# A change to a kernel

A Trainium2 kernel in Tile for eight cores. Each change is traced through the code before it is run; then its result is given, and at the end why.

## The inputs

From the reference program:

~~~python
kernel_name = 'mk_seq_postln_d1_jaxref_r4_5dc73c'
_drawn_inputs = setup_float32
def setup_float32(seed: int=0):
    np.random.seed(seed)
    _w = jnp.asarray
    def _L0_attn_setup():
        import jax, jax.numpy as jnp
        import numpy as np
        B, L, D = (8, 1024, 256)
        key = jax.random.key(0)
        k1, k2, k3, k4, k5 = jax.random.split(key, 5)
        s = 1.0 / np.sqrt(D)
        return {'x': jax.random.normal(k1, (B, L, D), dtype=jnp.float32), 'Wg': jax.random.uniform(k2, (1, D), dtype=jnp.float32, minval=-s, maxval=s), 'bg': jax.random.uniform(k3, (1,), dtype=jnp.float32, minval=-s, maxval=s), 'Wout': jax.random.uniform(k4, (D, D), dtype=jnp.float32, minval=-s, maxval=s), 'bout': jax.random.uniform(k5, (D,), dtype=jnp.float32, minval=-s, maxval=s)}
    _L0_attn_in = _L0_attn_setup()
    def _L0_ffn_setup():
        import jax, jax.numpy as jnp
        import numpy as np
        DIM = 256
        def _reference_tuple_inner(x, W_r, W_k, W_v, mu_r, mu_k):
            B, T, C = x.shape
            x_prev = jnp.concatenate([jnp.zeros((B, 1, C), x.dtype), x[:, :-1, :]], axis=1)
            xr = mu_r * x + (1.0 - mu_r) * x_prev
            xk = mu_k * x + (1.0 - mu_k) * x_prev
            r = jax.nn.sigmoid(jnp.einsum('btc,dc->btd', xr, W_r))
            k = jnp.einsum('btc,dc->btd', xk, W_k)
            k_act = jnp.square(jax.nn.relu(k))
            out = r * jnp.einsum('btc,dc->btd', k_act, W_v)
            new_state = x[:, -1, :]
            return (out, new_state)
        key = jax.random.key(0)
        ks = jax.random.split(key, 6)
        B, T, C = (8, 512, DIM)
        x = jax.random.normal(ks[0], (B, T, C), dtype=jnp.float32)
        s = 1.0 / np.sqrt(C)
        W_r = jax.random.uniform(ks[1], (C, C), jnp.float32, -s, s)
        W_k = jax.random.uniform(ks[2], (C, C), jnp.float32, -s, s)
        W_v = jax.random.uniform(ks[3], (C, C), jnp.float32, -s, s)
        mu_r = jax.random.uniform(ks[4], (C,), jnp.float32)
        mu_k = jax.random.uniform(ks[5], (C,), jnp.float32)
        return {'x': x, 'W_r': W_r, 'W_k': W_k, 'W_v': W_v, 'mu_r': mu_r, 'mu_k': mu_k}
    _L0_ffn_in = _L0_ffn_setup()
    _d = {'L0_attn_x': _L0_attn_in['x'], 'L0_attn_Wg': _L0_attn_in['Wg'], 'L0_attn_bg': _L0_attn_in['bg'], 'L0_attn_Wout': _L0_attn_in['Wout'], 'L0_attn_bout': _L0_attn_in['bout'], 'L0_ffn_W_r': _L0_ffn_in['W_r'], 'L0_ffn_W_k': _L0_ffn_in['W_k'], 'L0_ffn_W_v': _L0_ffn_in['W_v'], 'L0_ffn_mu_r': _L0_ffn_in['mu_r'], 'L0_ffn_mu_k': _L0_ffn_in['mu_k']}
    _x0 = _d['L0_attn_x']
    _d['L0_attn_x'] = jax.random.normal(jax.random.fold_in(jax.random.key(0), 1), (2, 2048, 256), dtype=_x0.dtype)
    del _x0
    return _d
def setup_float32(seed=0):
    import zlib
    import numpy as np
    out = dict(_drawn_inputs(seed))
    spreads = {}
    factors = {'L0_ffn_W_r': 3.084, 'L0_ffn_mu_r': 6.452}
    for name, (base, spread) in spreads.items():
        noise = np.random.default_rng([zlib.crc32(name.encode()), seed]).standard_normal(out[name].shape)
        drawn = base * np.exp(spread * noise) if base else spread * noise
        out[name] = jnp.asarray(drawn.astype(out[name].dtype))
    for name, factor in factors.items():
        out[name] = (out[name] * factor).astype(out[name].dtype)
    return out
def setup_inputs():
    return {k: jnp.asarray(v).astype(jnp.bfloat16) for k, v in setup_float32(0).items()}
~~~

## The kernel

This version passes the check below.

~~~python
from contextlib import ExitStack
from concourse import bass, mybir
from concourse.libnrt import (
    PhysicalAddress,
    get_dma_mask_from_physical,
    logical_to_physical_core_id,
)
from concourse.masks import make_identity
BF = mybir.dt.bfloat16
F32 = mybir.dt.float32
ACT = mybir.ActivationFunctionType
OP = mybir.AluOpType
POOL = mybir.EngineType.Pool
SP = mybir.EngineType.SP
NODE = 128
P = 128
T = 512
C = 256
NT = 4
EPS = 1e-5
N_WARM = 4
def input_shard_spec():
    return {"L0_attn_x": ("core_a", ("core_b", "hbm"), None)}
def _phys(node_id_4):
    return [logical_to_physical_core_id(lg, node_id_4, trn_type="TRN2") for lg in range(NODE)]
def _mask(src, dst, taken, n):
    free = get_dma_mask_from_physical(src, dst) & ~taken
    es = [e for e in range(16) if free >> e & 1][:n]
    assert len(es) == n
    return sum(1 << e for e in es)
def kernel(tc, ins, outs):
    nc = tc.nc
    x = ins["L0_attn_x"]
    out = outs[0]
    n_arms = NODE if _phys(0) == _phys(1) else 4 * NODE
    H = T // 2
    with ExitStack() as es:
        cst = es.enter_context(tc.sbuf_pool(name="cst", bufs=1))
        sb = es.enter_context(tc.sbuf_pool(name="sb", bufs=1))
        wk = es.enter_context(tc.sbuf_pool(name="wk", bufs=8))
        ps = es.enter_context(tc.psum_pool(name="ps", bufs=1))
        es.enter_context(
            tc.manual_schedule(
                engines={
                    mybir.EngineType.PE,
                    mybir.EngineType.Activation,
                    mybir.EngineType.DVE,
                    mybir.EngineType.Pool,
                }
            )
        )
        def bank(shape, dt, name, at):
            return ps.tile(shape, dt, name=name, tag=at)
        rcvE = sb.tile([7, C], BF, name="rcvE")
        rcvP = sb.tile([6, 2], F32, name="rcvP")
        rcvX = sb.tile([1, C], BF, name="rcvX")
        dumE = sb.tile([1, 6, C], BF, name="dumE")
        dumP = sb.tile([6, 2], F32, name="dumP")
        dumX = sb.tile([1, C], BF, name="dumX")
        gat = [sb.tile([P, 8, C], BF, name=f"gat{j}") for j in range(NT)]
        o = [sb.tile([P, C], BF, name=f"o{j}") for j in range(NT)]
        xn = sb.tile([P, NT, C], BF, name="xn")
        xv = x[0].rearrange("(j p) c -> p j c", p=P)
        for i in range(2):
            nc.sync.dma_start(out=xn[:, 2 * i : 2 * i + 2, :], in_=xv[:, 2 * i : 2 * i + 2, :])
        wg = cst.tile([P, 2], BF, name="wg")
        bg = cst.tile([P, 1], BF, name="bg")
        wnat = {}
        mus = {}
        def load_w(k):
            w = cst.tile([P, 2, C], BF, name="n_" + k)
            nc.sync.dma_start(out=w[:], in_=ins[k].rearrange("(h p) c -> p h c", p=P))
            wnat[k] = w
        def load_mu(k):
            m = cst.tile([P, 2], BF, name="b_" + k)
            nc.sync.dma_start(out=m[:], in_=ins[k].rearrange("(h p) -> p h", p=P))
            mus[k] = m
        load_w("L0_attn_Wout")
        load_w("L0_ffn_W_k")
        load_mu("L0_ffn_mu_k")
        load_mu("L0_ffn_mu_r")
        load_w("L0_ffn_W_r")
        load_w("L0_ffn_W_v")
        warm = cst.tile([P, T], BF, name="warm")
        nc.vector.memset(warm[:], 0.0)
        scr = cst.tile([P, 1], F32, name="scr")
        nc.scalar.activation(scr[:], warm[:, 0:1], ACT.Sigmoid)
        nc.gpsimd.dma_start(out=wg[:], in_=ins["L0_attn_Wg"][0].rearrange("(h p) -> p h", p=P))
        nc.gpsimd.dma_start(out=bg[:], in_=ins["L0_attn_bg"][None, :].broadcast_to([P, 1]))
        imp = cst.tile([P, H], BF, name="imp")
        nc.vector.memset(imp[:, P:H], 0.0)
        make_identity(nc, imp[:, 0:P])
        ident = imp[:, 0:P]
        nc.vector.memset(rcvE[:], 0.0)
        nc.vector.memset(rcvP[:], 1.0)
        nc.vector.memset(rcvX[:], 0.0)
        ones = cst.tile([1, P], BF, name="ones")
        nc.vector.memset(ones[:], 1.0)
        cAc = sb.tile([7, T], BF, name="cAc")
        nc.vector.memset(cAc[:], 1.0)
        mhalf = cst.tile([P, 2], F32, name="mhalf")
        nc.vector.memset(mhalf[:], -0.5)
        wps = bank([P, T], F32, "wps", "w")
        def warm_pe(t, n, w=T):
            for _ in range(n):
                nc.tensor.matmul(t[:, 0:w], warm[:, 0:P], warm[:, 0:w], start=True, stop=True)
        warm_pe(wps, N_WARM)
        with tc.collective(
            replica_groups=[list(range(8))],
            shared_outs=[t[:] for t in (rcvE, rcvP, rcvX, dumE, dumP, dumX, *gat)],
            sems=4 + 2 * NT,
        ) as cc:
            semE, semP, semX = cc.sems[0:3]
            semL = cc.sems[3]
            semG = cc.sems[4:]
            def arms(engines):
                for arm in tc.SwitchCoreId(engines, n=n_arms):
                    phys = _phys(arm.node_id_4 & 1)
                    r = arm.logical % 8
                    yield phys, arm.logical - r, r
            def send(phys, src, dst, out_ap, in_ap, sem, mask):
                pa = PhysicalAddress.from_phys(phys[dst])
                cc.remote_dma(
                    out_ap, in_ap, remote_sem=sem, local_sem=semL, pid=pa.pnc, routing_id=pa.rid, dma_engine_mask=mask
                )
            nc.sync.dma_start(out=rcvE[6:7, :], in_=ins["L0_attn_bout"][None, :])
            xT = sb.tile([P, 2, T], BF, name="xT")
            wgb = cst.tile([P, 2, P], BF, name="wgb")
            fbg = cst.tile([P, 2], F32, name="fbg")
            for h in range(2):
                nc.gpsimd.tensor_copy(wgb[:, h, :], wg[:, h : h + 1].broadcast_to([P, P]))
            nc.gpsimd.tensor_scalar(fbg[:, 1:2], bg[:], -1.0, None, OP.mult)
            nc.gpsimd.tensor_copy(fbg[:, 0:1], bg[:])
            m12 = {}
            def mu_split(mk):
                mc = cst.tile([P, 2], F32, name="mc_" + mk)
                md = cst.tile([P, 2], F32, name="md_" + mk)
                nc.gpsimd.tensor_copy(mc[:], mus[mk][:])
                nc.gpsimd.tensor_scalar(md[:], mc[:], -1.0, 1.0, OP.mult, OP.add)
                m12[mk] = (mc, md)
            mu_split("L0_ffn_mu_k")
            mu_split("L0_ffn_mu_r")
            for t in range(2):
                for h in range(2):
                    pt = bank([P, H], BF, f"pt{t}{h}", f"y{2 * t + h}")
                    for i in range(2):
                        nc.tensor.transpose(pt[:, i * P : (i + 1) * P], xn[:, 2 * t + i, h * P : (h + 1) * P], ident)
                    cp = nc.scalar.copy if h == 0 else nc.vector.tensor_copy
                    cp(xT[:, h, t * H : (t + 1) * H], pt[:])
            def w_transpose(k, at, between=None):
                pt = bank([P, 2, C], BF, "wpt" + k, at)
                for i in range(2):
                    for q in range(2):
                        nc.tensor.transpose(pt[:, i, q * P : (q + 1) * P], wnat[k][:, q, i * P : (i + 1) * P], ident)
                    if i == 0 and between is not None:
                        between()
                return pt
            a = sb.tile([P, T], F32, name="a")
            g = sb.tile([P, NT], F32, name="g")
            def gate(t):
                z = bank([P, H], F32, f"z{t}", f"r{1 + t}")
                for h in range(2):
                    nc.tensor.matmul(z[:], wgb[:, h, :], xT[:, h, t * H : (t + 1) * H], start=h == 0, stop=h == 1)
                nc.scalar.activation(a[:, t * H : (t + 1) * H], z[:], ACT.Sigmoid, bias=fbg[:, 1:2], scale=-1.0)
            wop = w_transpose("L0_attn_Wout", "r0", lambda: gate(0))
            woT = cst.tile([P, 2, C], BF, name="woT")
            nc.vector.tensor_copy(woT[:], wop[:])
            zc = bank([P, NT], F32, "zc", "w")
            for j in range(NT):
                for h in range(2):
                    nc.tensor.matmul(
                        zc[:, j : j + 1], xT[:, h, j * P : (j + 1) * P], wg[:, h : h + 1], start=h == 0, stop=h == 1
                    )
            nc.scalar.activation(g[:], zc[:], ACT.Sigmoid, bias=fbg[:, 0:1])
            gate(1)
            gimp = {}
            for j in (1, 3):
                gimp[j] = cst.tile([P, P], F32, name=f"gimp{j}")
                nc.gpsimd.tensor_tensor(gimp[j][:], ident, g[:, j : j + 1].broadcast_to([P, P]), OP.mult)
            A = [sb.tile([P, H if j % 2 == 0 else P], BF, name=f"A{j}") for j in range(NT)]
            for j in range(NT):
                lo = j * P
                n = A[j].shape[1]
                nc.vector.tensor_tensor_scan(A[j][:], a[:, lo : lo + n], gimp[j][:] if j in gimp else imp[:, 0:n], 0.0, OP.mult, OP.add)
            xw = sb.tile([P, NT, C], BF, name="xw")
            for j in range(NT):
                xp = bank([P, C], F32, f"xp{j}", f"r{j}" if j < 3 else "w")
                for h in range(2):
                    nc.tensor.matmul(xp[:], xT[:, h, j * P : (j + 1) * P], woT[:, h, :], start=h == 0, stop=h == 1)
                if j in gimp:
                    nc.scalar.copy(xw[:, j, :], xp[:])
                else:
                    nc.scalar.mul(xw[:, j, :], xp[:], g[:, j : j + 1])
            y = [bank([P, C], F32, f"y{j}", f"y{j}") for j in range(NT)]
            def acc(j, lhsT, rhs, start=False):
                nc.tensor.matmul(y[j][:], lhsT, rhs, start=start, stop=True, skip_group_check=True)
            def dec(i, j):
                off = (j - i) * P
                return A[i][:, off : off + P]
            sc = sb.tile([1, 2, 6], BF, name="sc")
            nc.gpsimd.tensor_copy(sc[:, 0, :], a[0:1, 0:1].broadcast_to([1, 6]))
            pa = sb.tile([1, 1], F32, name="pa")
            cb = sb.tile([1, 1], F32, name="cb")
            nc.gpsimd.tensor_tensor(pa[:], a[0:1, 0:1], a[0:1, H : H + 1], OP.mult)
            nc.gpsimd.tensor_tensor(
                sc[:, 1, :], pa[:].broadcast_to([1, 6]), A[0][0:1, H - 1 : H].broadcast_to([1, 6]), OP.mult
            )
            nc.gpsimd.tensor_tensor(cb[:], a[0:1, H : H + 1], A[2][0:1, H - 1 : H], OP.mult)
            def resid(j):
                acc(j, ident, xn[:, j, :], start=True)
            resid(0)
            ewA = bank([1, C], F32, "ewA", "r0")
            nc.tensor.matmul(ewA[:], A[0][:, H - 1 : H], xw[:, 0, :], start=True, stop=False)
            nc.tensor.matmul(ewA[:], A[1][:, P - 1 : P], xw[:, 1, :], start=False, stop=True)
            payEA = sb.tile([1, C], BF, name="payEA")
            nc.scalar.mul(payEA[:], ewA[:], cb[:])
            bc = bank([6, T], F32, "bc", "r1")
            nc.tensor.matmul(bc[:, 0:H], sc[:, 0, :], A[0][0:1, :], start=True, stop=True)
            nc.tensor.matmul(bc[:, H:T], sc[:, 1, :], A[2][0:1, :], start=True, stop=True)
            pp = sb.tile([6, 1], F32, name="pp")
            nc.vector.tensor_copy(pp[:], bc[:, T - 1 : T])
            ew = bank([1, C], F32, "ew", "r2")
            nc.tensor.matmul(ew[:], A[2][:, H - 1 : H], xw[:, 2, :], start=True, stop=False)
            nc.tensor.matmul(ew[:], A[3][:, P - 1 : P], xw[:, 3, :], start=False, stop=True)
            payEB = sb.tile([1, C], BF, name="payEB")
            nc.scalar.copy(payEB[:], ew[:])
            payA = sb.tile([1, C], BF, name="payA")
            nc.scalar.mul(payA[:], ewA[:], a[0:1, H : H + 1])
            wkp = w_transpose("L0_ffn_W_k", "w")
            resid(1)
            acc(0, dec(0, 0), xw[:, 0, :])
            acc(1, dec(0, 1), xw[:, 0, :])
            acc(1, dec(1, 1), xw[:, 1, :])
            resid(2)
            acc(2, dec(2, 2), xw[:, 2, :])
            for phys, base, r in arms([POOL]):
                s, me = r % 4, base + r
                b4 = base + r - s
                taken = 0
                for d in (1, 2):
                    dst = b4 + (s + d) % 4
                    m = _mask(phys[me], phys[dst], taken, 1)
                    taken |= m
                    tgt = rcvP if s + d < 4 else dumP
                    n = 4 if d == 1 else 2
                    send(phys, me, dst, tgt[6 - n : 6, d - 1 : d], pp[0:n, :], semP, m)
                masks = []
                for d in (1, 2, 3):
                    dst = b4 + (s + d) % 4
                    masks.append(_mask(phys[me], phys[dst], taken, 1))
                    taken |= masks[-1]
                for half, pay in enumerate((payEA, payEB)):
                    for d in (1, 2, 3):
                        row = 2 * (d - 1) + half
                        tgt = rcvE[row : row + 1, :] if s + d < 4 else dumE[0:1, row, :]
                        send(phys, me, b4 + (s + d) % 4, tgt, pay[:], semE, masks[d - 1])
            wk1 = cst.tile([P, 2, C], BF, name="wk1")
            wk2 = cst.tile([P, 2, C], BF, name="wk2")
            wr1 = cst.tile([P, 2, C], BF, name="wr1")
            wr2 = cst.tile([P, 2, C], BF, name="wr2")
            wvT = cst.tile([P, 2, C], BF, name="wvT")
            def evac_k1(i):
                nc.vector.tensor_scalar(wk1[:, i, :], wkp[:, i, :], m12["L0_ffn_mu_k"][0][:, i : i + 1], None, OP.mult)
            evac_k1(0)
            nc.scalar.mul(wk1[:, 1, :], wkp[:, 1, :], m12["L0_ffn_mu_k"][0][:, 1:2])
            for i in range(2):
                nc.scalar.mul(wk2[:, i, :], wkp[:, i, :], m12["L0_ffn_mu_k"][1][:, i : i + 1])
            wrp = w_transpose("L0_ffn_W_r", "r2")
            for m, w in enumerate((wr1, wr2)):
                for i in range(2):
                    nc.scalar.mul(w[:, i, :], wrp[:, i, :], m12["L0_ffn_mu_r"][m][:, i : i + 1])
            cc.wait_inc(semP, 2, acquire=[rcvP[:], dumP[:]])
            for lo in (0, H):
                nc.vector.tensor_scalar(
                    cAc[0:6, lo : lo + H], bc[:, lo : lo + H], rcvP[:, 0:1], rcvP[:, 1:2], OP.mult, OP.mult
                )
            cc.wait_inc(semE, 6, acquire=[rcvE[:], dumE[:]])
            def corr(j):
                acc(j, cAc[:, j * P : (j + 1) * P], rcvE[:])
            corr(0)
            corr(1)
            acc(2, A[2][0:1, 0:P], payA[:])
            corr(2)
            resid(3)
            for i in (2, 3):
                acc(3, dec(i, 3), xw[:, i, :])
            acc(3, A[2][0:1, P:H], payA[:])
            corr(3)
            wvp = w_transpose("L0_ffn_W_v", "w")
            nc.scalar.copy(wvT[:], wvp[:])
            wps2 = bank([P, T], F32, "wps2", "r0")
            warm_pe(wps2, 3)
            x1 = sb.tile([P, NT, C], BF, name="x1")
            x1T = sb.tile([P, 2, T + 2], BF, name="x1T")
            st1 = {}
            def bn1(j):
                st = wk.tile([P, 6], F32, name="st")
                nc.vector.bn_stats(st[:], y[j][:])
                st1[j] = st
            def ag1(j):
                mv = wk.tile([P, 2], F32, name="mv")
                nc.vector.bn_aggr(mv[:], st1[j][:])
                st1[j] = mv
            def ve1(j):
                mv = st1[j]
                ve = wk.tile([P, 1], F32, name="ve")
                rs = wk.tile([P, 1], F32, name="rs")
                nc.vector.tensor_scalar(ve[:], mv[:, 1:2], EPS, None, OP.add)
                nc.gpsimd.tensor_tensor(rs[:], ve[:], mhalf[:, 0:1], OP.pow)
                st1[j] = (mv[:, 0:1], rs[:])
            def norm1(j):
                m, rs = st1[j]
                nc.vector.tensor_scalar(x1[:, j, :], y[j][:], m, rs, OP.subtract, OP.mult)
            pts = {}
            def tr1(j, cp):
                pts[j] = bank([P, 2, P], BF, "x1pt", ("r2", "r0", "r1", "r2")[j])
                for h in range(2):
                    nc.tensor.transpose(pts[j][:, h, :], x1[:, j, h * P : (h + 1) * P], ident)
                if cp is not None:
                    ev1(j, cp)
            def ev1(j, cp):
                cp(x1T[:, :, 2 + j * P : 2 + (j + 1) * P], pts[j][:])
            def send_x():
                for phys, base, r in arms([POOL]):
                    s, me = r % 4, base + r
                    dst = base + r - s + (s + 1) % 4
                    tgt = rcvX if s < 3 else dumX
                    send(phys, me, dst, tgt[:], x1[P - 1 : P, 3, :], semX, _mask(phys[me], phys[dst], 0, 1))
            hps = []
            def halo():
                cc.wait_inc(semX, 1, acquire=[rcvX[:], dumX[:]])
                hp = bank([P, 2], F32, "hp", "y2")
                for h in range(2):
                    nc.tensor.matmul(hp[:, h : h + 1], rcvX[:, h * P : (h + 1) * P], ones[:, 0:1], start=True, stop=True)
                hps.append(hp)
            def ev_halo():
                nc.vector.tensor_copy(x1T[:, :, 1:2], hps[0][:])
            kps, rps, kas, rgs, vps, st2, y2s = {}, {}, {}, {}, {}, {}, {}
            where = {0: ("y1", "w"), 1: ("y0", "r0"), 2: ("y3", "r1"), 3: ("y0", "r0")}
            where_v = {1: "y2", 2: "r2", 3: "y3", 0: "r1"}
            def mm_k(j, parts=(0, 1), kr=(0, 1)):
                srcs = [[x1T[:, h, 2 - p + j * P : 2 - p + (j + 1) * P] for h in range(2)] for p in range(2)]
                if 0 in parts and 0 in kr:
                    kps[j] = bank([P, 2, P], F32, "kp", where[j][0])
                    rps[j] = bank([P, C], F32, "rp", where[j][1])
                def mm(out_, lhsT, rhs, first):
                    nc.tensor.matmul(out_, lhsT, rhs, start=first, stop=True, skip_group_check=True)
                for p in parts if 0 in kr else ():
                    for q in range(2):
                        for h in range(2):
                            w = (wk1, wk2)[p]
                            mm(kps[j][:, q, :], w[:, h, q * P : (q + 1) * P], srcs[p][h], p == 0 and q == 0 and h == 0)
                for p in parts if 1 in kr else ():
                    for h in range(2):
                        mm(rps[j][:], srcs[p][h], (wr1, wr2)[p][:, h, :], p == 0 and h == 0)
            def dve_k(j):
                kr = wk.tile([P, 2, P], BF, name="kr")
                ka = wk.tile([P, 2, P], BF, name="ka")
                nc.scalar.activation(kr[:], kps[j][:], ACT.Relu)
                nc.vector.tensor_tensor(ka[:], kr[:], kr[:], OP.mult)
                kas[j] = ka
            def act_k(j):
                kr = wk.tile([P, 2, P], BF, name="kr")
                ka = wk.tile([P, 2, P], BF, name="ka")
                nc.scalar.activation(kr[:], kps[j][:], ACT.Relu)
                nc.scalar.activation(ka[:], kr[:], ACT.Square)
                kas[j] = ka
            def act_r(j):
                rg = wk.tile([P, C], F32, name="rg")
                nc.scalar.activation(rg[:], rps[j][:], ACT.Sigmoid)
                rgs[j] = rg
            def mm_v(j):
                vp = bank([P, C], F32, "vp", where_v[j])
                for q in range(2):
                    nc.tensor.matmul(vp[:], kas[j][:, q, :], wvT[:, q, :], start=q == 0, stop=q == 1)
                vps[j] = vp
            def dve_y1(j):
                rv = wk.tile([P, C], BF, name="rv")
                nc.vector.tensor_tensor(rv[:], vps[j][:], rgs[j][:], OP.mult)
                y2s[j] = rv
            def dve_add(j):
                y2 = wk.tile([P, C], BF, name="y2")
                nc.vector.tensor_tensor(y2[:], y2s[j][:], x1[:, j, :], OP.add)
                y2s[j] = y2
            def dve_bn(j):
                st = wk.tile([P, 6], F32, name="st")
                nc.vector.bn_stats(st[:], y2s[j][:])
                st2[j] = st
            def dve_ag(j):
                mv = wk.tile([P, 2], F32, name="mv")
                nc.vector.bn_aggr(mv[:], st2[j][:])
                st2[j] = mv
            def dve_ve(j, act=False):
                mv = st2[j]
                ve = wk.tile([P, 1], F32, name="ve")
                rs = wk.tile([P, 1], F32, name="rs")
                nm = None
                nc.vector.tensor_scalar(ve[:], mv[:, 1:2], EPS, None, OP.add)
                nc.gpsimd.tensor_tensor(rs[:], ve[:], mhalf[:, 0:1], OP.pow)
                if act:
                    mn = wk.tile([P, 1], F32, name="mn")
                    nm = wk.tile([P, 1], F32, name="nm")
                    nc.vector.tensor_scalar(mn[:], mv[:, 0:1], -1.0, None, OP.mult)
                    nc.gpsimd.tensor_tensor(nm[:], mn[:], rs[:], OP.mult)
                st2[j] = (mv, rs, nm)
            def add_sum(j):
                y2 = wk.tile([P, C], BF, name="y2")
                sm = wk.tile([P, 1], F32, name="sm")
                nc.vector.tensor_tensor_reduce(
                    out=y2[:], in0=y2s[j][:], in1=x1[:, j, :], scale=1.0, scalar=0.0, op0=OP.add, op1=OP.add, accum_out=sm[:]
                )
                y2s[j] = y2
                st2[j] = sm
            def neg_mean(j):
                mn = wk.tile([P, 1], F32, name="mn")
                nc.vector.tensor_scalar(mn[:], st2[j][:], -1.0 / C, None, OP.mult)
                st2[j] = mn
            def act_dev(j):
                sq = wk.tile([P, C], BF, name="sq")
                ss = wk.tile([P, 1], F32, name="ss")
                nc.scalar.activation(sq[:], y2s[j][:], ACT.Square, bias=st2[j][:], accum_out=ss[:])
                st2[j] = (st2[j], ss)
            def var_eps(j):
                mn, ss = st2[j]
                ve = wk.tile([P, 1], F32, name="ve")
                rs = wk.tile([P, 1], F32, name="rs")
                nc.vector.tensor_scalar(ve[:], ss[:], 1.0 / C, EPS, OP.mult, OP.add)
                nc.gpsimd.tensor_tensor(rs[:], ve[:], mhalf[:, 0:1], OP.pow)
                st2[j] = (mn, rs)
            def norm2m(j):
                mn, rs = st2[j]
                nc.vector.tensor_scalar(o[j][:], y2s[j][:], mn[:], rs[:], OP.add, OP.mult)
            def norm2(j):
                mv, rs, nm = st2[j]
                if nm is None:
                    nc.vector.tensor_scalar(o[j][:], y2s[j][:], mv[:, 0:1], rs[:], OP.subtract, OP.mult)
                else:
                    nc.scalar.activation(o[j][:], y2s[j][:], ACT.Identity, bias=nm[:], scale=rs[:])
            outv = out.rearrange("b (s j p) c -> j p (b s) c", s=4, j=NT, p=P)
            def store_own(j, eng):
                eng.dma_start(out=outv[j, :, 0, :], in_=o[j][:])
            HP = P // 2
            PIECES = {j: ((semG[2 * j], 0, HP), (semG[2 * j + 1], HP, P)) for j in range(NT)}
            def send_o(*tiles):
                for phys, base, r in arms([POOL]):
                    me = base + r
                    if r:
                        for j, (sem, lo, hi) in ((j, piece) for j in tiles for piece in PIECES[j]):
                            send(
                                phys, me, base, gat[j][lo:hi, r, :], o[j][lo:hi, :], sem,
                                get_dma_mask_from_physical(phys[me], phys[base]),
                            )
            ca, cv = nc.scalar.copy, nc.vector.tensor_copy
            bn1(0)
            ag1(0)
            bn1(1)
            ve1(0)
            ag1(1)
            ve1(1)
            bn1(2)
            norm1(0)
            tr1(0, ca)
            ag1(2)
            norm1(1)
            tr1(1, ca)
            ve1(2)
            bn1(3)
            ag1(3)
            ve1(3)
            mm_k(0, (0,))
            mm_k(1, kr=(0,))
            norm1(2)
            tr1(2, None)
            norm1(3)
            dve_k(1)
            ev1(2, ca)
            mm_k(1, kr=(1,))
            act_r(1)
            tr1(3, ca)
            send_x()
            mm_v(1)
            mm_k(2, kr=(0,))
            act_k(2)
            dve_y1(1)
            dve_add(1)
            mm_k(2, kr=(1,))
            act_r(2)
            dve_bn(1)
            dve_ag(1)
            mm_k(3, kr=(0,))
            act_k(3)
            mm_v(2)
            dve_ve(1)
            halo()
            mm_k(3, kr=(1,))
            act_r(3)
            dve_y1(2)
            ev_halo()
            mm_v(3)
            mm_k(0, (1,), kr=(0,))
            act_k(0)
            norm2(1)
            send_o(1)
            dve_add(2)
            dve_bn(2)
            mm_k(0, (1,), kr=(1,))
            act_r(0)
            mm_v(0)
            dve_y1(3)
            dve_ag(2)
            dve_ve(2)
            add_sum(3)
            neg_mean(3)
            act_dev(3)
            norm2(2)
            send_o(2)
            dve_y1(0)
            var_eps(3)
            dve_add(0)
            dve_bn(0)
            norm2m(3)
            send_o(3)
            dve_ag(0)
            dve_ve(0)
            norm2(0)
            send_o(0)
            store_own(3, nc.gpsimd)
            store_own(0, nc.gpsimd)
            for phys, base, r in arms([POOL, SP]):
                if r == 0:
                    total = sum(get_dma_mask_from_physical(phys[base + q], phys[base]).bit_count() for q in range(1, 8))
                    for j in (1, 2, 3, 0):
                        if j in (1, 2):
                            store_own(j, nc.sync)
                        for sem, lo, hi in PIECES[j]:
                            cc.wait_inc(sem, total, acquire=[gat[j][lo:hi]])
                            nc.sync.dma_start(out=outv[j, lo:hi, 1:8, :], in_=gat[j][lo:hi, 1:8, :])
                nloc = 9
                if r:
                    per = get_dma_mask_from_physical(phys[base + r], phys[base]).bit_count()
                    nloc += per * sum(len(v) for v in PIECES.values())
                cc.wait_inc(
                    semL, nloc, block_collective=True,
                    acquire_for_writing=[pp[:], payEA[:], payEB[:], x1[:], *(t[:] for t in o)],
                )
~~~

## The check

Each version is built for the chip and then run in the instruction-level simulator with its race detector on. The run must end, and the outputs must be finite and agree with the reference within bounds. A version can fail by a data race, a semaphore race, a deadlock, NaN or inf, wrong values, a read of memory that it has not written, or a refusal by the build. The simulator fills memory that was never written with NaN and refuses most reads of bytes that still belong to an earlier tile. Tile gives a tile its slot at its first write; tiles of one tag take their slots in the order in which the code first writes them, while other ready work may be reordered; a deadlock over slots is found when the kernel is built. The race detector takes semaphore waits and drains, with what follows from them, as order. Queue order serves between TensorE's matmuls and transposes, except in the row-tile case below; on another engine it does not order a compute instruction's write after an earlier compute instruction's read, whatever the distance. It also counts as data races, when nothing orders them, two engines on one PSUM bank and 32-partition quadrant, reads included; two matmuls from different row tiles of one tiling mode into one bank and quadrant; and two Pool instructions in which different Q7 cores both read or both write the same 16 partitions, the cores being counted from each operand's start partition. A wait on an engine's compute instruction covers its earlier compute instructions. Most reads of SBUF or PSUM bytes last written under another tensor's name are refused, padding included.

## Change 1, to the kernel above

~~~diff
--- before.py
+++ after.py
@@ -303,10 +303,8 @@
                 st1[j] = mv
             def ve1(j):
                 mv = st1[j]
-                ve = wk.tile([P, 1], F32, name="ve")
                 rs = wk.tile([P, 1], F32, name="rs")
-                nc.vector.tensor_scalar(ve[:], mv[:, 1:2], EPS, None, OP.add)
-                nc.gpsimd.tensor_tensor(rs[:], ve[:], mhalf[:, 0:1], OP.pow)
+                nc.gpsimd.tensor_scalar(rs[:], mv[:, 1:2], EPS, -0.5, OP.add, OP.pow)
                 st1[j] = (mv[:, 0:1], rs[:])
             def norm1(j):
                 m, rs = st1[j]
@@ -390,19 +388,11 @@
                 mv = wk.tile([P, 2], F32, name="mv")
                 nc.vector.bn_aggr(mv[:], st2[j][:])
                 st2[j] = mv
-            def dve_ve(j, act=False):
+            def dve_ve(j):
                 mv = st2[j]
-                ve = wk.tile([P, 1], F32, name="ve")
                 rs = wk.tile([P, 1], F32, name="rs")
-                nm = None
-                nc.vector.tensor_scalar(ve[:], mv[:, 1:2], EPS, None, OP.add)
-                nc.gpsimd.tensor_tensor(rs[:], ve[:], mhalf[:, 0:1], OP.pow)
-                if act:
-                    mn = wk.tile([P, 1], F32, name="mn")
-                    nm = wk.tile([P, 1], F32, name="nm")
-                    nc.vector.tensor_scalar(mn[:], mv[:, 0:1], -1.0, None, OP.mult)
-                    nc.gpsimd.tensor_tensor(nm[:], mn[:], rs[:], OP.mult)
-                st2[j] = (mv, rs, nm)
+                nc.gpsimd.tensor_scalar(rs[:], mv[:, 1:2], EPS, -0.5, OP.add, OP.pow)
+                st2[j] = (mv, rs)
             def add_sum(j):
                 y2 = wk.tile([P, C], BF, name="y2")
                 sm = wk.tile([P, 1], F32, name="sm")
@@ -431,11 +421,8 @@
                 mn, rs = st2[j]
                 nc.vector.tensor_scalar(o[j][:], y2s[j][:], mn[:], rs[:], OP.add, OP.mult)
             def norm2(j):
-                mv, rs, nm = st2[j]
-                if nm is None:
-                    nc.vector.tensor_scalar(o[j][:], y2s[j][:], mv[:, 0:1], rs[:], OP.subtract, OP.mult)
-                else:
-                    nc.scalar.activation(o[j][:], y2s[j][:], ACT.Identity, bias=nm[:], scale=rs[:])
+                mv, rs = st2[j]
+                nc.vector.tensor_scalar(o[j][:], y2s[j][:], mv[:, 0:1], rs[:], OP.subtract, OP.mult)
             outv = out.rearrange("b (s j p) c -> j p (b s) c", s=4, j=NT, p=P)
             def store_own(j, eng):
                 eng.dma_start(out=outv[j, :, 0, :], in_=o[j][:])
@@ -453,16 +440,16 @@
             ca, cv = nc.scalar.copy, nc.vector.tensor_copy
             bn1(0)
             ag1(0)
+            ve1(0)
             bn1(1)
-            ve1(0)
             ag1(1)
             ve1(1)
             bn1(2)
             norm1(0)
             tr1(0, ca)
-            ag1(2)
             norm1(1)
             tr1(1, ca)
+            ag1(2)
             ve1(2)
             bn1(3)
             ag1(3)
@@ -496,12 +483,12 @@
             act_r(3)
             dve_y1(2)
             ev_halo()
+            dve_add(2)
             mm_v(3)
             mm_k(0, (1,), kr=(0,))
             act_k(0)
             norm2(1)
             send_o(1)
-            dve_add(2)
             dve_bn(2)
             mm_k(0, (1,), kr=(1,))
             act_r(0)
~~~

### Trace

1. The hunks, in order.
 - `ve1`: drops the `ve` tile and the DVE add. One `nc.gpsimd.tensor_scalar(rs[:], mv[:, 1:2], EPS, -0.5, OP.add, OP.pow)` replaces two instructions. Touches tags `ve`, `rs`, `mv`.
 - `dve_ve`: same fusion. The `act` argument and the `mn`/`nm` branch go, and `st2[j]` becomes a pair.
 - `norm2`: unpacks a pair and keeps only the DVE form.
 - Call order, first norm: `ve1(0)` moves above `bn1(1)`; `ag1(2)` moves below `norm1(1)` and `tr1(1, ca)`.
 - Call order, second part: `dve_add(2)` moves from after `send_o(1)` to just after `ev_halo()`.
 No shape, PSUM tag or collective semaphore is edited.

2. The new instruction's operands. `rs` is F32 [128, 1] in SBUF from `wk`, and `mv[:, 1:2]` is F32 [128, 1] in SBUF at a 4-byte offset, aligned to its element. No PSUM is involved, which matters because the Trainium skill's PSUM page states that GpSimd cannot touch PSUM. Is the form legal? The kernel already issues `nc.gpsimd.tensor_scalar(md[:], mc[:], -1.0, 1.0, OP.mult, OP.add)`, two immediates and two ops on Pool, and already issues `OP.pow` on Pool through `tensor_tensor(rs[:], ve[:], mhalf[:, 0:1], OP.pow)`. Only the combination is new: pow in the second op slot with an immediate exponent. The Trainium skill does not say whether each ALU op is allowed in that slot, so a small refusal risk remains; nothing printed points to one.

3. The value. Old: ve = var + 1e-5 in F32, then ve ** -0.5 with `mhalf` = -0.5. New: (var + 1e-5) ** -0.5 in one pass. Operand order: op0 takes the input and the first scalar, op1 takes that result as base and -0.5 as exponent. This matches `md`, which must be 1 - mu, so mult by -1 comes first and add 1 second. A variance of about 1 gives about 1. The base is at least about 1e-5, so pow cannot give NaN. The values agree.

4. Who writes `mv` before the Pool read? `nc.vector.bn_aggr(mv[:], st1[j][:])` writes both columns on DVE. Previously DVE read column 1 and Pool read `ve`; now Pool reads DVE's `mv` directly. Tile records a read after write on the same tile and makes Pool wait for the aggregation. `norm1` then reads `mv[:, 0:1]` and `rs` on DVE. The `rs` wait on Pool covers Pool's instruction, which itself waited for `bn_aggr`; the DVE read of `mv` after the DVE write is also a dependency tracked by Tile, as it must be, since the Trainium skill's VectorE page warns that the pipeline drain alone does not make a same-engine read-after-write safe. All reads of `mv` are ordered after its write.

5. Slots in `wk`, 8 per tag. `mv`: `ag1` 4 times plus `dve_ag` for 1, 2, 0 makes 7. `st`: 4 + 3 = 7. `rs`: `ve1` 4, `dve_ve` 3, `var_eps` 1, total 8. `ve`: now only `var_eps`, 1. `y2`: `dve_add` for 1, 2, 0 and `add_sum` 1, total 4. `mn`: `neg_mean`, 1. No tag wraps, so no slot is reused and neither a slot deadlock nor a write over a pending read of these tiles can arise.

6. Pool against Pool. All the new Pool operands start at partition 0 over 128 partitions, so core k serves partitions 16k to 16k+15 in each of them, and two such instructions do not put different cores on one group of partitions. `var_eps` still uses `mhalf`, written by the DVE memset before, and still reads its own `ve`. The former read of `mhalf` in the other places is merely gone. No conflict in this step.

7. Python names. `dve_ve(1)`, `dve_ve(2)`, `dve_ve(0)` are called without `act`, so the dropped argument is not missed. `norm2(1)`, `norm2(2)`, `norm2(0)` each follow their `dve_ve` and unpack two items. Tile 3 goes `add_sum`, `neg_mean`, `act_dev`, `var_eps`, `norm2m`; it never enters `norm2`. Its `st2[3]` pair is `(mn, rs)`, consumed in `norm2m`. The unpacking is consistent.

8. First reordering, run on DVE: bn1(0), ag1(0), bn1(1), ag1(1), bn1(2), norm1(0), norm1(1), ag1(2), bn1(3), ag1(3), norm1(2), norm1(3). On Pool: rs0, rs1, rs2, rs3, then `send_x`. Can a cycle form? norm1(0) needs rs0, which needs ag1(0), first on DVE. norm1(1) needs rs1, which needs ag1(1), before bn1(2). rs2 needs ag1(2), which now stands behind norm1(1); norm1(1) does not need rs2. norm1(2) needs rs2, and ag1(2) precedes it. `ve1(1)` uses `st1[1]` after `ag1(1)` replaced it. `ve1(2)` follows `ag1(2)`. Every wait points backwards.

9. PSUM in that stretch. PE still issues tr1(0) to `r2`, tr1(1) to `r0`, then `mm_k(0, (0,))` to `y1` and `w`, then `mm_k(1, kr=(0,))` to `y0`. `kp` for tile 0 takes bank `y1`, last read by norm1(1), before it in both versions. `y0` was last read by norm1(0). The Act copies `ca` after tr1 are in the same order, and `ag1(2)` touches only SBUF. The first writes per PSUM tag keep their order, so bank handovers are as they stood and Tile waits for each earlier reader.

10. Second reordering. `dve_y1(2)` sets `y2s[2] = rv` and reads `vps[2]` in `r2`. Then `ev_halo()`, then `dve_add(2)` reads `rv` and `x1[:, 2, :]`, writing the second `y2` slot. Its inputs exist: `rv` by the DVE instruction two places earlier, `x1[:, 2, :]` by norm1(2). Does the move delay something that others wait for? `norm2(1)` now follows it on DVE and `send_o(1)` on Pool waits for `o[1]`; dve_add(2) waits on nothing from Pool after that point. `ev_halo` still precedes `mm_k(0, (1,), kr=(0,))`, so column 1 of `x1T` is written before PE reads it. `dve_bn(2)` still follows `dve_add(2)`. The order of `y2` first writes is tiles 1, 2, 3, 0 as before.

11. Collectives. Counts: `send` calls are untouched, 2 + 6 + 1 = 9 for `nloc` plus the gather ones. Pool's sends follow the same order. The lowered reads in `send_o(1)` still wait for norm2(1) through `o[1]`. Removal of the Pool and DVE statistic instructions took only their own dependency waits with them, and `rs` now carries that chain.

12. Weighing. No fault was found. The riskiest new access is Pool's read of `mv[:, 1:2]`, closed by `bn_aggr(mv[:], ...)` in the same tile and never rewritten with 7 of 8 slots. The residual doubt is the builder's view of pow as the second op of a Pool `tensor_scalar`. The version is expected to pass.

Verdict before the run: it passes the check (chance of passing: 90 in 100).

### Result

The version was refused by the build.

~~~text
AssertionError: tensor_scalar on nc.gpsimd: op0=add and op1=pow must each be one of bypass, add, subtract, mult, max, min, is_equal, is_gt, is_ge, is_le, is_lt, the Pool engine's TENSOR_SCALAR op set (neuron-cc: NCC_IXCG966 "Instruction engine check failed (Pool)"; a bit-vector op pair is a Vector-engine-only form there, NCC_IBIR766). not_equal and the bit-vector ops run on nc.vector.tensor_scalar; divide, pow, mod and abs_max on neither engine's tensor_scalar
~~~

## Trying a fix

The message refuses a `tensor_scalar` on `nc.gpsimd` with op0=add and op1=pow: add is in the Pool engine's op set, pow is in neither engine's. The change brings this pair in with `nc.gpsimd.tensor_scalar(rs[:], mv[:, 1:2], EPS, -0.5, OP.add, OP.pow)`, in `ve1` and again in `dve_ve`; `ve1(0)` is traced first, so it meets the check first. Step 2 took `OP.pow` inside `tensor_tensor` as precedent, but that is another instruction. A repair must take the power through `tensor_tensor` with `mhalf[:, 0:1]`, as `var_eps` does, and keep the add off DVE. An add alone on Pool does so. The power cannot move to `nc.vector.tensor_scalar`, which the message also excludes. Both helpers need the mend; the reorderings stay.

~~~diff
--- before.py
+++ after.py
@@ -305,5 +305,7 @@
                 mv = st1[j]
                 rs = wk.tile([P, 1], F32, name="rs")
-                nc.gpsimd.tensor_scalar(rs[:], mv[:, 1:2], EPS, -0.5, OP.add, OP.pow)
+                ve = wk.tile([P, 1], F32, name="ve")
+                nc.gpsimd.tensor_scalar(ve[:], mv[:, 1:2], EPS, None, OP.add)
+                nc.gpsimd.tensor_tensor(rs[:], ve[:], mhalf[:, 0:1], OP.pow)
                 st1[j] = (mv[:, 0:1], rs[:])
             def norm1(j):
@@ -392,5 +394,7 @@
                 mv = st2[j]
                 rs = wk.tile([P, 1], F32, name="rs")
-                nc.gpsimd.tensor_scalar(rs[:], mv[:, 1:2], EPS, -0.5, OP.add, OP.pow)
+                ve = wk.tile([P, 1], F32, name="ve")
+                nc.gpsimd.tensor_scalar(ve[:], mv[:, 1:2], EPS, None, OP.add)
+                nc.gpsimd.tensor_tensor(rs[:], ve[:], mhalf[:, 0:1], OP.pow)
                 st2[j] = (mv, rs)
             def add_sum(j):
~~~

Both forms already build on Pool: a `tensor_scalar` with None as second scalar writes `fbg`, and `tensor_tensor` with `OP.pow` served the passing kernel. Tag `ve` gets 4 + 3 + 1 = 8 first writes in 8 slots, so none is reused. Both Pool instructions start at partition 0, so each core reads its own share, and Tile orders the pair. The remaining risk is a fault in the two reorderings that the refusal hid; their waits all point backwards. Chance of passing: 93 in 100.

The patched version passed the check.

The run confirms that no further fault stood behind the refusal, in the simulator; it did not go to a chip. The patch cures the fault for the check and gives up only the fusion: Pool issues two instructions per call, while the add stays off DVE and both reorderings stay. Neither hunk was tested alone. "A repair must take the power through `tensor_tensor`" is too strong: the message excludes `pow` only from `tensor_scalar`. Keeping the add off DVE is no condition of a repair either: the version before the change has it there and passes. It only keeps what the change set out to do. No other printed `tensor_scalar` uses `OP.pow`.

## Why change 1 failed

The rule that decides is the build's own: an engine's `tensor_scalar` accepts an op in either slot only if the op belongs to that instruction's set for the engine. It comes from the refusal, and it is asserted while the kernel is being built. Before the change these lines kept the power in `tensor_tensor`, with `mhalf` as its second input, and left only an add to `tensor_scalar`.

On a chip. The build refuses this version, so no program exists and nothing reaches a chip.

The trace in hindsight. Step 2 reached the right place and closed it wrongly. It took an op accepted by `tensor_tensor` as acceptable to `tensor_scalar`, and held that "nothing printed points to one". The `md` line uses only `mult` and `add`, so it is no evidence for `pow`. "Only the combination is new" understates the step taken: no `tensor_scalar` of the passing kernel has `pow` in either slot. The printed hint was the kernel's own form: a separate `mhalf` tile filled with -0.5 and a separate `ve` tile, where a two-op `tensor_scalar` would have saved an instruction in `ve1` and in `dve_ve` (`var_eps` already fills both op slots with `mult` and `add`). That suggests that the form was unavailable, but does not prove it; the op set itself comes from the message.

Step 12 named this doubt as the residual one, yet left about a tenth for all faults together. Step 3's arithmetic is right but describes an instruction that the build refuses. The counts in step 5 (7 `mv`, 7 `st`, 8 `rs`, 4 `y2`) recount correctly; its single `ve` becomes 8 in the patched version, which still fits the 8 slots.

To carry over. When a change puts an op into either op slot of a `tensor_scalar`, check that op against the `tensor_scalar` op set of that engine; `pow` is in neither Pool's nor the Vector engine's.
